# A change to a kernel

A Trainium2 kernel in raw Bass. Each change is traced through the code before it is run; then its result is given, and at the end why.

## The inputs

From the reference program:

~~~python
kernel_name = 'mk_prb_d1_jaxref_r8_6e9a6e'
~~~

The reference program's inputs, by name, type and shape:

~~~text
L0_attn_x: float32 [16, 256, 256]
L0_attn_wq: float32 [256, 256]
L0_attn_wk: float32 [256, 256]
L0_attn_wv: float32 [256, 256]
L0_attn_wo: float32 [256, 256]
L0_attn_fq1_w: float32 [16, 16]
L0_attn_fq1_b: float32 [16]
L0_attn_fq2_w: float32 [16, 16]
L0_attn_fq2_b: float32 [16]
L0_attn_fk1_w: float32 [16, 16]
L0_attn_fk1_b: float32 [16]
L0_attn_fk2_w: float32 [16, 16]
L0_attn_fk2_b: float32 [16]
L0_attn_norm_w: float32 [16]
L0_ffn_router_w: float32 [8, 256]
L0_ffn_gate_w: float32 [8, 512, 256]
L0_ffn_up_w: float32 [8, 512, 256]
L0_ffn_down_w: float32 [8, 256, 512]
~~~

## The kernel

This version passes the check below. Parts that the changes do not touch are left out, as marked.

~~~python
from contextlib import ExitStack
import concourse.bass as bass
from concourse import mybir
from concourse.alu_op_type import AluOpType as ALU
F32 = mybir.dt.float32
F32R = mybir.dt.float32r
BF16 = mybir.dt.bfloat16
I32 = mybir.dt.int32
U32 = mybir.dt.uint32
ACT = mybir.ActivationFunctionType
X_AXIS = mybir.AxisListType.X
P = 128
NT = 4096
D = 256
KC = D // P
BLK = 512
NBLK = NT // BLK
TT = BLK // P
DK = 16
HH = P // DK
PAIRS = HH // 2
NE = 8
NI = 512
IC = NI // P
# ... lines 25 to 27 left out
AUG = D + NE
FT = 256
SUB = FT // P
# ... lines 31 to 39 stand in the diff
def pair(p):
    g = p % 2 * 2
    return p // 4, p // 2 % 2, (g, g + 1)
class Chain:
    def __init__(self, eng, sem, base=None):
        self.eng, self.sem, self.base, self.n = eng, sem, base, 0
    def link(self, ins):
        ins.then_inc(self.sem, 1)
        self.n += 1
        self.eng.wait_ge(self.sem, self.n if self.base is None else self.base + self.n)
class TileCounts:
# ... lines 51 to 56 left out
    def load_next(self, e):
        n = self.eng.value_load(self.n_tiles[0:1, bass.ds(e, 1)], min_val=MIN_TILES, max_val=MAX_TILES)
        self.eng.reg_mov(self.following, n)
    def now(self):
        return self.eng.snap(self.present, min_val=MIN_TILES, max_val=MAX_TILES)
    def step(self):
        self.eng.reg_mov(self.present, self.following)
def build(nc, x, wqk_nat, small, wvr, wo, wffn, out):
    ctx = ExitStack()
    with ctx:
        def sb(name, shape, dt=F32):
            return ctx.enter_context(nc.sbuf_tensor(name, shape, dt))
        def ps(name, shape, dt=F32):
            return ctx.enter_context(nc.psum_tensor(name, shape, dt))
# ... lines 71 to 76 left out
        ident = sb("ident", [P, P])
        head_mask = sb("head_mask", [P, HH, DK])
        head_mean = sb("head_mean", [P, P])
        causal = sb("causal", [P, P])
        before = sb("before", [P, P], BF16)
        ones_bf = sb("ones_bf", [P, P], BF16)
        lo_iota = sb("lo_iota", [P, P])
        hi_iota = sb("hi_iota", [P, NT // P])
# ... lines 85 to 91 stand in the diff
        wqk_hi = sb("wqk_hi", [P, 4, KC, D], F32R)
        wqk_lo = sb("wqk_lo", [P, 4, KC, D], F32R)
        wvr_hi = sb("wvr_hi", [P, KC, AUG], F32R)
# ... lines 95 to 98 left out
        w_raw = sb("w_raw", [P, WE])
        w_hi = [sb("w_hi0", [P, WE], F32R)]
        w_lo = [sb("w_lo0", [P, WE], F32R)]
        base = sb("base", [P, TT + 1, NE])
# ... lines 103 to 109 stand in the diff
        ph1 = ExitStack()
        def sb1(name, shape, dt=F32):
            return ph1.enter_context(nc.sbuf_tensor(name, shape, dt))
        xa = sb1("xa", [P, TT, D])
        stats = sb1("stats", [P, TT, 6])
        mv = sb1("mv", [P, TT, 2])
        rstd_x = sb1("rstd_x", [P, TT])
# ... lines 117 to 120 left out
        slot_i = sb1("slot_i", [P, TT, NE], I32)
        lo_i = sb1("lo_i", [P, TT, NE], I32)
        xna = sb1("xna", [P, TT, AUG])
# ... lines 124 to 133 stand in the diff
        s_sb = sb1("s_sb", [P, NS, 4, P])
        sq = sb1("sq", [P, 2, BLK])
        rstd_o = sb1("rstd_o", [P, 2, BLK])
# ... lines 137 to 164 left out
        idx_f = sb2("idx_f", [P, NE, NT // P])
        cnt_i = sb2("cnt_i", [1, NE], I32)
        xg = sb2("xg", [P, SUB, AUG])
        g_idx = sb2("g_idx", [P, SUB], U32)
        gT_hi = sb2("gT_hi", [P, KC, FT], F32R)
        gT_lo = sb2("gT_lo", [P, KC, FT], F32R)
        sg = sb2("sg", [P, IC, FT])
        h = sb2("h", [P, IC, FT])
        h_hi = sb2("h_hi", [P, IC, FT], F32R)
# ... lines 174 to 180 stand in the diff
        kt_banks = [A[0], A[3]]
        wo_banks = [A[2], A[1]]
# ... lines 183 to 192 stand in the diff
                 "gathered xg_free ghi_ok glo_ok gu_ps silu_ok h_free hhi_ok hlo_ok y_ps ya_ok yd_ok "
# ... lines 194 to 200 stand in the diff
         gathered, xg_free, ghi_ok, glo_ok, gu_ps, silu_ok, h_free, hhi_ok, hlo_ok, y_ps, ya_ok, yd_ok,
         wt_ok, scattered_a, scattered_b, pool_gate, dve_gate, pe_gate, act_gate, whi_ok) = [sems[n] for n in names.split()]
        nat = w_raw[:, 0:2 * KC * D].rearrange("p (m c k) -> p m c k", m=2, c=KC)
# ... lines 204 to 210 left out
        def _(sp):
            sp.dma_start(xa[:, :, :], x_blk[0]).then_inc(x_in, DMA)
            sp.dma_start(smalls[:, :], small).then_inc(small_in, DMA)
            sp.dma_start(nat, wqk_nat).then_inc(natural, DMA)
            sp.dma_start(wvr_raw, wvr).then_inc(vo_in, DMA)
            sp.dma_start(wo_raw, wo).then_inc(vo_in, DMA)
# ... lines 217 to 248 left out
        def _(pool):
# ... lines 250 to 267 left out
            g.affine_select(out=head_mask[:, :, :], in_=head_mask[:, :, :], compare_op=ALU.is_ge, fill=0.0,
                            base=DK - 1, pattern=[[DK, HH], [0, DK]], channel_multiplier=-1).then_inc(pool_step, 1)
            pool.wait_ge(pool_step, 11)
            g.tensor_scalar(head_mean[:, :], head_mask[:, :, :].rearrange("p h d -> p (h d)"), 1.0 / DK, None,
                            ALU.mult).then_inc(masks, 1)
# ... lines 273 to 281 left out
                   allow_small_or_imprecise_dtypes=True)
            g.memset(base[:, :, :], 0.0)
# ... lines 284 to 294 stand in the diff
                                ALU.subtract).then_inc(onlo_ok, 1)
            def low_piece(par, c0):
                whi = w_hi[par][:, bass.ds(c0, PW)]
                g.tensor_tensor(w_lo[par][:, bass.ds(c0, PW)], w_raw[:, bass.ds(c0, PW)], whi.bitcast(F32),
                                ALU.subtract).then_inc(wsplit, 1)
            def add_rows():
                for sub, landed in enumerate((scattered_a, scattered_b)):
                    pool.indirect_dma_start(
                        out=out, out_offset=bass.IndirectOffsetOnAxis(ap=s_idx[:, sub:sub + 1], axis=0),
                        in_=ybuf[:, sub, :], in_offset=None, compute_op=ALU.add).then_inc(landed, DMA)
            def add_zeros(n):
                if n == 0:
                    pool.wait_ge(xn_ok, NBLK)
                    pool.wait_ge(yout_free, 2 * DMA)
                    g.iota(s_idx[:, :], pattern=[[P, SUB]], base=0, channel_multiplier=1).then_inc(pool_step, 1)
                    g.memset(ybuf[:, :, :], 0.0).then_inc(pool_step, 1)
                    pool.wait_ge(pool_step, 13)
                else:
                    pool.wait_ge(scattered_a, n * DMA)
                    pool.wait_ge(scattered_b, n * DMA)
                add_rows()
# ... lines 316 to 332 stand in the diff
                first_half(s + 1, False, False)
            second_half(NBLK - 2, False)
# ... lines 335 to 339 left out
            step = pool.alloc_register("pool_steps")
            pool.reg_mov(step, 13)
            def link(ins):
                ins.then_inc(pool_step, 1)
                pool.wait_ge(pool_step, pool.snap(step) + 1)
                pool.reg_add(step, step, 1)
                pool.sem_inc(pool_gate, 1)
            pool.wait_ge(tab_ok, 1)
            pool.wait_ge(table_in, DMA * NBLK)
            done = pool.alloc_register("tiles_done")
            col1 = pool.alloc_register("col1")
# ... lines 351 to 362 stand in the diff
                        in_offset=bass.IndirectOffsetOnAxis(ap=g_idx[:, sub:sub + 1], axis=0)).then_inc(gathered, DMA)
            def scatter():
                n = pool.snap(done)
                pool.wait_ge(scattered_a, (n + 1) * DMA)
# ... lines 367 to 392 stand in the diff
            scatter()
            pool.reg_add(done, done, 1)
            pool.wait_ge(scattered_a, (pool.snap(done) + 1) * DMA)
            pool.wait_ge(scattered_b, (pool.snap(done) + 1) * DMA)
        @block.scalar
        def _(act):
            a = nc.scalar
            a.preload_act_table_set("natural_log_exp_and_others")
            def token_rstd(s):
# ... lines 402 to 404 left out
                a.activation(rstd_x[:, :], ln_x[:, :], ACT.Exp, scale=-0.5).then_inc(rs0_ok, 1)
            def head_rstd(s, half):
                act.wait_ge(ms_ps, 2 * s + half + 1)
                a.activation(ln_o[:, half, :], ms_bank[:, :], ACT.Ln, bias=eps[:, 0:1]).then_inc(ln_o_ok, 1)
                act.wait_ge(ln_o_ok, 2 * s + half + 1)
                a.activation(rstd_o[:, half, :], ln_o[:, half, :], ACT.Exp, scale=-0.5).then_inc(ro_ok, 1)
            def heads_hi(s, half):
                act.wait_ge(on_ok, 2 * s + half + 1)
                a.activation(on_hi[:, half, :], on[:, half, :], ACT.Copy).then_inc(onhi_ok, 1)
            def front(s, banks=xt_banks):
                for c in range(KC):
                    act.wait_ge(xt_ps, KC * s + c + 1)
                    a.activation(xT_hi[:, c, :], banks[c][:, :], ACT.Copy).then_inc(xhi_ok, 1)
            def one_hot_tokens(s):
                act.wait_ge(slot_ok, s + 1)
                a.activation(oh_rhs[:, :, 0, :], oh_hi[:, :, :], ACT.Copy, scale=part[:, 0:1])
                for t in range(TT):
                    e = slice(t * NE, (t + 1) * NE)
                    last = a.activation(oh_rhs[:, e, 1, :], oh_hi[:, e, :], ACT.Copy, scale=tile_no[:, t:t + 1])
# ... lines 424 to 432 stand in the diff
                             scale=DK ** -0.5).then_inc(t2_ok, 1)
            def high_piece(par, c0):
                a.activation(w_hi[par][:, bass.ds(c0, PW)], w_raw[:, bass.ds(c0, PW)], ACT.Copy).then_inc(whi_ok, 1)
            def values_out(s, t):
                act.wait_ge(v_ps, TT * s + (1, 3, 2, 4)[t])
                a.activation(vz[:, t, :, 0:4:3, :], values_banks[t][:, 0:D].rearrange("p (g e d) -> p g e d", e=2, d=DK),
                             ACT.Copy).then_inc(v_ok, 1)
            def keys_by_token(s, half):
                act.wait_ge(kt_ps, 2 * s + half + 1)
                a.activation(k_tok[:, half, :, :].rearrange("p b m -> p (b m)"), kt_banks[half][:, 0:2 * P],
                             ACT.Copy).then_inc(kt_ok, 1)
            def squares(s, half):
                act.wait_ge(pv_ps, 4 * s + 2 * (half + 1))
                a.activation(sq[:, half, :], O[half][:, :], ACT.Square).then_inc(sq_ok, 1)
            def first_half(s, first, last):
# ... lines 448 to 460 left out
                    token_rstd(s + 1)
                if not first:
# ... lines 463 to 468 stand in the diff
                        high_piece(0, piece * PW)
                keys_by_token(s, 1)
                squares(s, 0)
            def second_half(s, last):
                if not last:
                    front(s + 1)
                head_rstd(s, 0)
                if not last:
# ... lines 477 to 483 stand in the diff
                act.wait_ge(fused_ps, f + 1)
                a.activation(wqk_hi[:, f, :, :].rearrange("p c n -> p (c n)"), A[f][:, :], ACT.Copy).then_inc(setup_act, 1)
            act.wait_ge(setup_dve, 1)
# ... lines 487 to 492 stand in the diff
                first_half(s + 1, False, False)
            second_half(NBLK - 2, False)
# ... lines 495 to 501 left out
            done = act.alloc_register("act_tiles")
            act.reg_mov(done, 0)
            wcol = act.alloc_register("act_weight_col")
            act.reg_mov(wcol, 0)
# ... lines 506 to 545 stand in the diff
        def _(dve):
            v = nc.vector
            chain_reg = dve.alloc_register("dve_base")
            dve.reg_mov(chain_reg, 0)
            def norm_stats(s, chain):
                dve.wait_ge(x_in, DMA * s + DMA)
# ... lines 552 to 554 left out
                dve.sem_inc(dve_gate, 1)
# ... lines 556 to 558 left out
                v.tensor_scalar(var_eps[:, :], mv[:, :, 1], LN_EPS, None, ALU.add).then_inc(var_ok, 1)
            def norm_refine(s, chain):
                dve.wait_ge(rs0_ok, s + 1)
                chain.link(v.tensor_tensor(newton[:, :], rstd_x[:, :], rstd_x[:, :], ALU.mult))
# ... lines 563 to 576 stand in the diff
            def logits_out(s, half):
                dve.wait_ge(v_ok, TT * s + 2 * half + 2)
# ... lines 579 to 596 stand in the diff
                v.tensor_tensor(ls[:, :, :], lg[:, :, :], mx[:, :].unsqueeze(2).to_broadcast([P, TT, NE]),
                                ALU.subtract).then_inc(ls_ok, 1)
            def softmax_tail(s, chain):
                dve.wait_ge(ex_ok, s + 1)
                chain.link(v.tensor_reduce(sm[:, :], ex[:, :, :], axis=X_AXIS, op=ALU.add))
# ... lines 602 to 608 stand in the diff
                    v.tensor_tensor(c_gt[:, :, :, :], pf, pe, ALU.is_gt)
                    chain.link(v.tensor_tensor(c_eq[:, :, :, :], pf, pe, ALU.is_equal))
                if step == 1:
                    chain.link(v.tensor_tensor(c_eq[:, :, :, :], c_eq[:, :, :, :],
                                               lower_e[:, :, :].unsqueeze(1).to_broadcast([P, TT, NE, NE]), ALU.mult))
                    chain.link(v.tensor_tensor(c_gt[:, :, :, :], c_gt[:, :, :, :], c_eq[:, :, :, :], ALU.add))
                if step == 2:
                    chain.link(v.tensor_tensor(c_gt[:, :, :, :], c_gt[:, :, :, :], pf, ALU.mult))
# ... lines 617 to 622 stand in the diff
                    dve.wait_ge(rank_ps, s + 1)
                    for t in range(TT):
                        chain.link(v.tensor_tensor(base[:, t + 1, :], base[:, t, :],
                                                   rank_bank[:, TT * NE + t * NE:TT * NE + (t + 1) * NE], ALU.add))
                    v.tensor_tensor(slot[:, :, :], rank_bank[:, 0:TT * NE].rearrange("p (t e) -> p t e", t=TT),
                                    base[:, 0:TT, :], ALU.add).then_inc(rank_ok, 1)
# ... lines 629 to 644 left out
            def one_hot(s, t):
                ins = v.tensor_tensor(oh_lo[:, t * NE:(t + 1) * NE, :], lo_iota[:, :].unsqueeze(1).to_broadcast([P, NE, P]),
# ... lines 647 to 652 left out
            def state(s, half):
                dve.wait_ge(kv_ps, 2 * s + half + 1)
                v.tensor_tensor(kv[:, half, :, :], kt_banks[half][:, 2 * P:4 * P].rearrange("p (n m) -> p n m", n=2),
                                head_mask[:, :, :].rearrange("p h d -> p (h d)").unsqueeze(1).to_broadcast([P, 2, P]),
                                ALU.mult).then_inc(kv_ok, 1)
            def add_residual(s, i):
                if i == 0:
                    dve.wait_ge(xr_in, DMA * s + DMA)
                    dve.wait_ge(yout_free, DMA * s + DMA)
                dve.wait_ge(wo_ps, 2 * s + i + 1)
                v.tensor_tensor(yout[:, 2 * i:2 * i + 2, :], wo_banks[i][:, :].rearrange("p (t d) -> p t d", t=2),
                                xr[:, 2 * i:2 * i + 2, :], ALU.add).then_inc(y_ok, 1)
            def add_indices(s):
                dve.wait_ge(idx_ps, s + 1)
                v.tensor_tensor(idx_acc[:, :, :, :].rearrange("p e a n -> p (e a n)"),
                                idx_bank[:, :], idx_acc[:, :, :, :].rearrange("p e a n -> p (e a n)"),
                                ALU.add).then_inc(idx_ok, 1)
                v.tensor_scalar(tile_no[:, :], tile_no[:, :], float(TT), None, ALU.add)
# ... lines 671 to 724 stand in the diff
                if last:
# ... lines 726 to 734 stand in the diff
            dve.wait_ge(masks, 1)
            for f in range(4):
                v.tensor_tensor(feat[:, f, :].rearrange("p (h d) -> p h d", h=HH), head_mask[:, :, :],
# ... lines 738 to 749 stand in the diff
                tokens_low(0, c, S)
            for f in range(4):
                dve.wait_ge(setup_act, f + 1)
                v.tensor_tensor(wqk_lo[:, f, :, :].rearrange("p c n -> p (c n)"), A[f][:, :],
                                wqk_hi[:, f, :, :].rearrange("p c n -> p (c n)").bitcast(F32),
                                ALU.subtract).then_inc(fused_ok, 1)
            dve.wait_ge(vo_in, 2 * DMA)
# ... lines 757 to 763 left out
            v.tensor_tensor(wo_lo[:, :, :], wo_raw, wo_hi[:, :, :].bitcast(F32), ALU.subtract).then_inc(split_ok, 1)
# ... lines 765 to 782 left out
            add_indices(NBLK - 1)
            dve.wait_ge(idx_ok, NBLK + 1)
# ... lines 785 to 791 stand in the diff
            chain.link(v.memset(n_tiles[:, NE:NE + 1], MIN_TILES))
            chain.link(v.tensor_scalar(n_tiles[:, 0:NE], cnt_i[:, :], MIN_TILES, None, ALU.max))
            v.memset(h[:, :, 0:1], 0.0).then_inc(h_free, IC)
            v.memset(h[:, :, 3:4], 0.0).then_inc(wt_ok, 1)
# ... lines 796 to 798 left out
            done = dve.alloc_register("dve_tiles")
# ... lines 800 to 802 left out
            def tokens_lo(n):
                dve.wait_ge(ghi_ok, n + 1)
                v.tensor_tensor(gT_lo[:, :, :].rearrange("p c t -> p (c t)"), A[0][:, :],
                                gT_hi[:, :, :].rearrange("p c t -> p (c t)").bitcast(F32), ALU.subtract).then_inc(glo_ok, 1)
# ... lines 807 to 846 stand in the diff
        def _(pe):
            mm = nc.tensor.matmul
# ... lines 849 to 852 left out
            def transposes(s, c, banks=xt_banks):
                pe.wait_ge(xn_ok, s + 1)
                for t in range(TT):
                    last = nc.tensor.transpose(banks[c][:, t * P:(t + 1) * P], xna[:, t, c * P:(c + 1) * P], ident[:, :])
                last.then_inc(xt_ps, 1)
# ... lines 858 to 862 left out
            def values_logits(s, t):
                tok = slice(t * P, (t + 1) * P)
                for c in range(KC):
                    o = product(values_banks[t][:, 0:AUG], xT_hi[:, c, tok], xT_lo[:, c, tok],
                                wvr_hi[:, c, :], wvr_lo[:, c, :], KC, c)
                o.then_inc(v_ps, 1)
# ... lines 869 to 893 stand in the diff
                    for b in range(2):
# ... lines 895 to 906 stand in the diff
                pe.wait_ge(sq_ok, 2 * s + half + 1)
                mm(ms_bank[:, :], head_mean[:, :], sq[:, half, :], start=True, stop=True).then_inc(ms_ps, 1)
# ... lines 909 to 917 left out
            def output_projection(s, i):
                pe.wait_ge(onlo_ok, 2 * s + 2)
                for t in (2 * i, 2 * i + 1):
                    tok = slice(t * P, (t + 1) * P)
                    for half in range(2):
                        o = product(wo_banks[i][:, t % 2 * D:(t % 2 + 1) * D], on_hi[:, half, tok], on_lo[:, half, tok],
# ... lines 924 to 932 stand in the diff
                for b in range(2):
                    rhs = vz[:, 2 * b, half * PAIRS:(half + 1) * PAIRS, 0:4:3, :]
                    o = mm(kt_banks[half][:, (2 + b) * P:(3 + b) * P], k_tok[:, half, b, :], rhs, start=True, stop=True)
                o.then_inc(kv_ps, 1)
            def ranks(s):
                pe.wait_ge(sel_ok, s + 1)
                chosen = sel[:, :, :].rearrange("p t e -> p (t e)")
# ... lines 940 to 951 stand in the diff
                    pe.wait_ge(ln_o_ok, 2 * s)
                values_logits(s, 1)
                values_logits(s, 3)
                pe.wait_ge(lg_ok, 2 * s + 1)
# ... lines 956 to 958 left out
                pe.wait_ge(lg_ok, 2 * s + 2)
                project(q_banks[1][1], 1, 1).then_inc(proj_ps, 1)
# ... lines 961 to 963 left out
                project(k_banks[1][0], 2, 1)
                pe.wait_ge(kv_ok, 2 * s + 1)
# ... lines 966 to 972 stand in the diff
                values(s, 1)
                keys_by_token(s, 1)
# ... lines 975 to 1037 left out
            done = pe.alloc_register("pe_tiles")
# ... lines 1039 to 1048 left out
            tiles = TileCounts(pe, n_tiles)
            with pe.Fori(0, NE // 2) as ep:
                for par in range(2):
# ... lines 1052 to 1055 left out
                    with pe.Fori(0, n):
# ... lines 1057 to 1069 left out
                        for ic in range(IC):
                            pe.wait_ge(hlo_ok, t * IC + (ic + 1))
                            w = slice(down0 + ic * D, down0 + (ic + 1) * D)
                            for sub in range(SUB):
                                tok = slice(sub * P, (sub + 1) * P)
# ... lines 1075 to 1106 left out
~~~

## The check

Each version is built for the chip and then run in the instruction-level simulator with its race detector on. The run must end, and the outputs must be finite and agree with the reference within bounds. A version can fail by a data race, a semaphore race, a deadlock, NaN or inf, wrong values, a read of memory that it has not written, or a refusal by the build. The simulator fills memory that was never written with NaN and refuses most reads of bytes that still belong to an earlier tile.

## Change 1, to the kernel above

~~~diff
--- before.py
+++ after.py
@@ -31,9 +31,9 @@
 MAX_TILES = NT // FT
 MIN_TILES = 2
 WE = KC * NI * 2 + IC * D
-PIECES = 4
+PIECES = 8
 PW = WE // PIECES
-NGROUP = 2 * 2 * PAIRS
+NPAIR = 2 * PAIRS
 NS = 8
 LAG = 2
 DMA = 16
@@ -85,7 +85,6 @@
         part = sb("part", [P, 1])
         lower_e = sb("lower_e", [P, NE, NE])
         parity = sb("parity", [P, 2])
-        parity_b = sb("parity_b", [P, 2])
         eps = sb("eps", [P, 1])
         bq2 = sb("bq2", [P, 1])
         smalls = sb("smalls", [P, 4 * DK + 5])
@@ -103,7 +102,7 @@
         from_end = sb("from_end", [P, TT])
         tile_no = sb("tile_no", [P, TT])
         idx_acc = sb("idx_acc", [P, NE, 2, NT // P])
-        idx_all = sb("idx_all", [P, NE * (NT // P)], U32)
+        idx_all = sb("idx_all", [P, NE * (NT // P) + SUB], U32)
         n_tiles = sb("n_tiles", [1, NE + 1], I32)
         ybuf = sb("ybuf", [P, SUB, D])
         s_idx = sb("s_idx", [P, SUB], U32)
@@ -124,10 +123,11 @@
         xT_hi = sb1("xT_hi", [P, KC, BLK], F32R)
         xT_lo = sb1("xT_lo", [P, KC, BLK], F32R)
         t2q = sb1("t2q", [P, 2, BLK])
-        t2k = sb1("t2k", [P, 2, 2, BLK])
+        nmr_x = sb1("nmr_x", [P, TT])
+        t2k = sb1("t2k", [P, 2, BLK])
         q = sb1("q", [P, 2, BLK])
-        kz = sb1("kz", [P, 2, 2, BLK])
-        kf = sb1("kf", [P, 2, 2, P])
+        k = sb1("k", [P, 2, BLK])
+        qz = sb1("qz", [P, 2, 2, BLK])
         k_tok = sb1("k_tok", [P, 2, 2, P])
         kv = sb1("kv", [P, 2, 2, P])
         vz = sb1("vz", [P, TT, 2 * PAIRS, 4, DK])
@@ -174,7 +174,8 @@
         h_lo = sb2("h_lo", [P, IC, FT], F32R)
         w_tok = sb2("w_tok", [P, (NE * MAX_TILES + 1) * SUB * NE])
         A = [ps(f"A{i}", [P, 512]) for i in range(4)]
-        S = [ps(f"S{i}", [P, 512]) for i in range(2)]
+        S_both = ps("S", [P, 2, 512])
+        S = [S_both[:, i, :] for i in range(2)]
         k_banks = [(A[0], A[2]), (A[3], A[0])]
         q_banks = [(A[1], A[3]), (A[2], A[1])]
         values_banks = [A[0], A[1], A[2], A[3]]
@@ -183,10 +184,9 @@
         rank_bank = idx_bank = A[0]
         ms_bank = A[1]
         xt_banks = [A[2], A[0]]
-        scores_banks = S
         O = [ps(f"O{i}", [P, 512]) for i in range(2)]
         names = ("small_in vo_in natural masks counts feat_ok fused_ps fused_ok split_ok setup_dve setup_act "
-                 "x_in xn_ok xt_ps xhi_ok xlo_ok lg_ok proj_ps t2_ok qk_ok v_ps v_ok kf_ok kt_ps kt_ok kv_ps kv_ok "
+                 "x_in xn_ok xt_ps xhi_ok xlo_ok lg_ok proj_ps t2_ok qk_ok qz_ok xstat_ok v_ps v_ok kt_ps kt_ok kv_ps kv_ok "
                  "s_ps s_ok pv_ps sq_ok ms_ps ro_ok var_ok rs0_ok ln_x_ok ln_o_ok on_ok onhi_ok onlo_ok wo_ps xr_in yout_free y_ok "
                  "ls_ok ex_ok sel_ok rank_ps rank_ok slot_ok lo_ok oh_ok idx_ps idx_ok w_ok table_in "
                  "dve_step pool_step tab_ok w_in wsplit "
@@ -194,7 +194,7 @@
                  "wt_ok scattered_a scattered_b pool_gate dve_gate pe_gate act_gate whi_ok")
         sems = {n: sem(n) for n in names.split()}
         (small_in, vo_in, natural, masks, counts, feat_ok, fused_ps, fused_ok, split_ok, setup_dve, setup_act,
-         x_in, xn_ok, xt_ps, xhi_ok, xlo_ok, lg_ok, proj_ps, t2_ok, qk_ok, v_ps, v_ok, kf_ok, kt_ps, kt_ok, kv_ps, kv_ok,
+         x_in, xn_ok, xt_ps, xhi_ok, xlo_ok, lg_ok, proj_ps, t2_ok, qk_ok, qz_ok, xstat_ok, v_ps, v_ok, kt_ps, kt_ok, kv_ps, kv_ok,
          s_ps, s_ok, pv_ps, sq_ok, ms_ps, ro_ok, var_ok, rs0_ok, ln_x_ok, ln_o_ok, on_ok, onhi_ok, onlo_ok, wo_ps, xr_in, yout_free, y_ok,
          ls_ok, ex_ok, sel_ok, rank_ps, rank_ok, slot_ok, lo_ok, oh_ok, idx_ps, idx_ok, w_ok, table_in,
          dve_step, pool_step, tab_ok, w_in, wsplit,
@@ -284,11 +284,6 @@
             g.memset(idx_acc[:, :, :, :], 0.0)
             g.memset(vz[:, :, :, :, :], 0.0).then_inc(counts, 1)
             g.memset(yout[:, 0, 0:1], 0.0).then_inc(yout_free, DMA)
-            def first_keys(s, half):
-                pool.wait_ge(qk_ok, 6 * s + (2, 6)[half])
-                first = [kz[:, half, par, :].rearrange("p (b c m) -> p b c m", b=2, c=2)[:, :, 0, :]
-                         for par in range(2)]
-                g.tensor_tensor(kf[:, half, :, :], first[0], first[1], ALU.add).then_inc(kf_ok, 1)
             def outputs_low(s, half):
                 pool.wait_ge(onhi_ok, 2 * s + half + 1)
                 g.tensor_tensor(on_lo[:, half, :], on[:, half, :], on_hi[:, half, :].bitcast(F32),
@@ -316,17 +311,13 @@
             def first_half(s, first, last):
                 if not first:
                     outputs_low(s - 1, 1)
-                first_keys(s, 1)
                 if last:
                     for piece in range(PIECES):
                         pool.wait_ge(whi_ok, piece + 1)
                         low_piece(0, piece * PW)
                     add_zeros(0)
             def second_half(s, last):
-                if not last:
-                    first_keys(s + 1, 0)
                 outputs_low(s, 0)
-            first_keys(0, 0)
             first_half(0, True, False)
             with pool.Fori(0, NBLK - 2) as s:
                 second_half(s, False)
@@ -351,12 +342,13 @@
             col2 = pool.alloc_register("col2")
             for r in (done, col1, col2):
                 pool.reg_mov(r, 0)
-            def gather(col):
+            def next_index(col):
+                link(g.tensor_copy(g_idx[:, :], idx_all[:, bass.ds(pool.snap(col, min_val=0, max_val=NE * (NT // P)), SUB)]))
+            def gather():
                 n = pool.snap(done)
                 pool.wait_ge(xg_free, n + 1)
                 pool.wait_ge(wt_ok, n + 1)
                 pool.sem_inc(pool_gate, 1)
-                link(g.tensor_copy(g_idx[:, :], idx_all[:, bass.ds(col, SUB)]))
                 for sub in range(SUB):
                     pool.indirect_dma_start(
                         out=xg[:, sub, :], out_offset=None, in_=table,
@@ -367,26 +359,34 @@
                 pool.wait_ge(scattered_b, (n + 1) * DMA)
                 pool.sem_inc(pool_gate, 1)
                 link(g.tensor_copy(s_idx[:, :], idx_all[:, bass.ds(pool.snap(col2, min_val=0, max_val=NE * (NT // P) - SUB), SUB)]))
-                pool.wait_ge(ya_ok, n)
-                pool.wait_ge(yd_ok, n)
-                pool.sem_inc(pool_gate, 1)
-                add_rows()
+                for sub, (scaled, landed) in enumerate(((ya_ok, scattered_a), (yd_ok, scattered_b))):
+                    pool.wait_ge(scaled, n)
+                    pool.sem_inc(pool_gate, 1)
+                    pool.indirect_dma_start(
+                        out=out, out_offset=bass.IndirectOffsetOnAxis(ap=s_idx[:, sub:sub + 1], axis=0),
+                        in_=ybuf[:, sub, :], in_offset=None, compute_op=ALU.add).then_inc(landed, DMA)
             pool.wait_ge(yout_free, DMA * (NBLK + 1))
+            link(g.memset(idx_all[:, NE * (NT // P):], 0))
+            next_index(pool.snap(done))
             tiles = TileCounts(pool, n_tiles)
             with pool.Fori(0, NE) as e:
                 n = tiles.now()
                 tiles.load_next(e + 1)
                 with pool.Fori(0, n) as j:
                     col = pool.snap(e * (NT // P) + j * SUB)
-                    gather(col)
+                    gather()
                     with pool.If(pool.snap(done) > LAG - 1):
                         scatter()
                     pool.sem_inc(pool_gate, 1)
                     pool.reg_add(done, done, 1)
                     pool.reg_mov(col2, col1)
                     pool.reg_mov(col1, col)
+                    pool.wait_ge(gathered, pool.snap(done) * (SUB * DMA))
+                    pool.sem_inc(pool_gate, 1)
+                    next_index(col + SUB)
+                next_index(e * (NT // P) + NT // P)
                 tiles.step()
-            gather(0)
+            gather()
             scatter()
             pool.reg_add(done, done, 1)
             pool.reg_mov(col2, col1)
@@ -424,9 +424,22 @@
                 last.then_inc(oh_ok, 1)
             def keys2(s, half):
                 act.wait_ge(proj_ps, 4 * s + (1, 4)[half])
+                a.activation(t2k[:, half, :], k_banks[half][1][:, :], ACT.Identity,
+                             bias=smalls[:, 4 * DK + 3:4 * DK + 4]).then_inc(t2_ok, 1)
+            def norm_apply(s, first=False):
+                act.wait_ge(xstat_ok, s + 1)
+                if not first:
+                    act.wait_ge(table_in, DMA * s)
+                    act.wait_ge(xt_ps, KC * s)
+                for t in range(TT):
+                    last = a.activation(xna[:, t, 0:D], xa[:, t, :], ACT.Identity, bias=nmr_x[:, t:t + 1],
+                                        scale=rstd_x[:, t:t + 1])
+                last.then_inc(xn_ok, 1)
+            def queries_masked(s, half):
+                act.wait_ge(qk_ok, 4 * s + half + 2)
                 for par in range(2):
-                    a.activation(t2k[:, half, par, :], k_banks[half][1][:, :], ACT.Identity, bias=parity_b[:, par:par + 1],
-                                 scale=parity[:, par:par + 1]).then_inc(t2_ok, 1)
+                    last = a.activation(qz[:, half, par, :], q[:, half, :], ACT.Copy, scale=parity[:, par:par + 1])
+                last.then_inc(qz_ok, 1)
             def queries2(s, half):
                 act.wait_ge(proj_ps, 4 * s + half + 2)
                 a.activation(t2q[:, half, :], q_banks[half][1][:, :], ACT.Identity, bias=bq2[:, 0:1],
@@ -463,6 +476,9 @@
                     one_hot_tokens(s - 1)
                 queries2(s, 1)
                 keys2(s, 1)
+                queries_masked(s, 1)
+                if not last:
+                    norm_apply(s + 1)
                 if last:
                     act.wait_ge(w_in, DMA)
                     for piece in range(PIECES):
@@ -477,7 +493,10 @@
                     keys2(s + 1, 0)
                     queries2(s + 1, 0)
                 heads_hi(s, 0)
+                if not last:
+                    queries_masked(s + 1, 0)
             token_rstd(0)
+            norm_apply(0, True)
             for f in range(4):
                 if f == 2:
                     front(0, S)
@@ -487,6 +506,7 @@
             act.wait_ge(counts, 1)
             keys2(0, 0)
             queries2(0, 0)
+            queries_masked(0, 0)
             first_half(0, True, False)
             with act.Fori(0, NBLK - 2) as s:
                 second_half(s, False)
@@ -506,40 +526,48 @@
             def tokens_hi(n):
                 act.wait_ge(xg_free, n + 2)
                 a.activation(gT_hi[:, :, :].rearrange("p c t -> p (c t)"), A[0][:, :], ACT.Copy).then_inc(ghi_ok, 1)
+            def token_weights(n):
                 a.activation(w_tok[:, bass.ds(n * (SUB * NE), SUB * NE)].rearrange("p (a e) -> p a e", a=SUB),
                              xg[:, :, D:AUG], ACT.Copy).then_inc(wt_ok, 1)
             def outputs_a(t):
                 act.wait_ge(y_ps, t * SUB + 1)
                 act.wait_ge(scattered_a, (t + 2) * DMA)
+                act.wait_ge(wt_ok, t + 2)
                 c = act.snap(wcol, min_val=0, max_val=NE * MAX_TILES * SUB * NE)
                 a.activation(ybuf[:, 0, :], O[0][:, 0:D], ACT.Copy, scale=w_tok[:, bass.ds(c, 1)]).then_inc(ya_ok, 1)
-            def tile(e):
+            def tile(e, split=False):
                 t = act.snap(done, min_val=0, max_val=NE * MAX_TILES - 1)
+                outputs_a(t)
+                if split:
+                    act.wait_ge(w_in, (e + 2) * DMA)
+                    act.sem_inc(act_gate, 1)
+                    high_piece(1 - e_par, 0)
+                    high_piece(1 - e_par, PW)
                 for ic in range(IC):
                     act.wait_ge(gu_ps, t * IC + (ic + 1))
                     a.activation(sg[:, ic, :], bank_gu(ic)[:, 0:FT], ACT.Silu).then_inc(silu_ok, 1)
+                    if split:
+                        high_piece(1 - e_par, (2 + ic) * PW)
+                    if ic == IC - 1:
+                        tokens_hi(t + 1)
                     act.wait_ge(h_free, t * IC + (ic + 1 + IC))
                     a.activation(h_hi[:, ic, :], h[:, ic, :], ACT.Copy).then_inc(hhi_ok, 1)
-                    if ic == 1:
-                        outputs_a(t)
-                tokens_hi(t + 1)
+                token_weights(t + 1)
+                if split:
+                    high_piece(1 - e_par, 6 * PW)
+                    high_piece(1 - e_par, 7 * PW)
                 act.reg_mov(wcol, t * (SUB * NE) + e)
                 act.reg_add(done, done, 1)
             tokens_hi(0)
+            token_weights(0)
             tiles = TileCounts(act, n_tiles)
             with act.Fori(0, NE // 2) as ep:
-                for par in range(2):
+                for e_par in range(2):
                     n = tiles.now()
-                    tiles.load_next(ep * 2 + (par + 1))
-                    act.wait_ge(w_in, (ep * 2 + (par + 2)) * DMA)
-                    act.sem_inc(act_gate, 1)
-                    for piece in range(PIECES // 2):
-                        high_piece(1 - par, piece * PW)
-                    tile(ep * 2 + par)
-                    for piece in range(PIECES // 2, PIECES):
-                        high_piece(1 - par, piece * PW)
+                    tiles.load_next(ep * 2 + (e_par + 1))
+                    tile(ep * 2 + e_par, True)
                     with act.Fori(1, n):
-                        tile(ep * 2 + par)
+                        tile(ep * 2 + e_par)
                     tiles.step()
             outputs_a(act.snap(done, min_val=0, max_val=NE * MAX_TILES))
         @block.vector
@@ -563,14 +591,7 @@
                 chain.link(v.tensor_tensor(newton[:, :], newton[:, :], var_eps[:, :], ALU.mult))
                 chain.link(v.tensor_scalar(newton[:, :], newton[:, :], -0.5, 1.5, ALU.mult, ALU.add))
                 chain.link(v.tensor_tensor(rstd_x[:, :], rstd_x[:, :], newton[:, :], ALU.mult))
-            def norm_apply(s, first=False):
-                if not first:
-                    dve.wait_ge(table_in, DMA * s)
-                    dve.wait_ge(xt_ps, KC * s)
-                for t in range(TT):
-                    last = v.tensor_scalar(xna[:, t, 0:D], xa[:, t, :], mv[:, t, 0:1], rstd_x[:, t:t + 1],
-                                           ALU.subtract, ALU.mult)
-                last.then_inc(xn_ok, 1)
+                v.scalar_tensor_tensor(nmr_x[:, :], mv[:, :, 0], -1.0, rstd_x[:, :], ALU.mult, ALU.mult).then_inc(xstat_ok, 1)
             def tokens_low(s, c, banks=xt_banks):
                 dve.wait_ge(xhi_ok, KC * s + c + 1)
                 v.tensor_tensor(xT_lo[:, c, :], banks[c][:, :], xT_hi[:, c, :].bitcast(F32), ALU.subtract).then_inc(xlo_ok, 1)
@@ -579,18 +600,18 @@
                 v.tensor_copy(lg[:, half, :], values_banks[half][:, D:AUG])
                 v.tensor_copy(lg[:, half + 2, :], values_banks[half + 2][:, D:AUG]).then_inc(lg_ok, 1)
             def queries(s, half):
-                dve.wait_ge(t2_ok, 6 * s + half + 3)
+                dve.wait_ge(t2_ok, 4 * s + half + 2)
                 v.scalar_tensor_tensor(q[:, half, :], q_banks[half][0][:, :], smalls[:, 4 * DK:4 * DK + 1], t2q[:, half, :],
                                        ALU.add, ALU.mult).then_inc(qk_ok, 1)
             def keys(s, half):
-                for par in range(2):
-                    dve.wait_ge(t2_ok, 6 * s + (1, 5)[half] + par)
-                    v.scalar_tensor_tensor(kz[:, half, par, :], k_banks[half][0][:, :], smalls[:, 4 * DK + 2:4 * DK + 3],
-                                           t2k[:, half, par, :], ALU.add, ALU.mult).then_inc(qk_ok, 1)
-            def masked_scores(s, i):
-                dve.wait_ge(s_ps, NGROUP * s + i + 1)
-                v.tensor_tensor(s_sb[:, i % NS, :, :], scores_banks[i % 2][:, :].rearrange("p (n c) -> p n c", n=4),
-                                causal[:, :].unsqueeze(1).to_broadcast([P, 4, P]), ALU.mult).then_inc(s_ok, 1)
+                dve.wait_ge(t2_ok, 4 * s + (1, 4)[half])
+                v.scalar_tensor_tensor(k[:, half, :], k_banks[half][0][:, :], smalls[:, 4 * DK + 2:4 * DK + 3],
+                                       t2k[:, half, :], ALU.add, ALU.mult).then_inc(qk_ok, 1)
+            def masked_scores(s, p):
+                dve.wait_ge(s_ps, 2 * NPAIR * s + 2 * p + 2)
+                v.tensor_tensor(s_sb[:, 2 * p % NS:2 * p % NS + 2, :, :].rearrange("p a n c -> p (a n) c"),
+                                S_both[:, :, :].rearrange("p a (n c) -> p (a n) c", n=4),
+                                causal[:, :].unsqueeze(1).to_broadcast([P, 8, P]), ALU.mult).then_inc(s_ok, 1)
             def softmax_head(s, chain):
                 dve.wait_ge(lg_ok, 2 * s + 2)
                 chain.link(v.tensor_reduce(mx[:, :], lg[:, :, :], axis=X_AXIS, op=ALU.max))
@@ -602,7 +623,7 @@
                 chain.link(v.reciprocal(sm[:, :], sm[:, :]))
                 chain.link(v.tensor_tensor(pr[:, :, :], ex[:, :, :], sm[:, :].unsqueeze(2).to_broadcast([P, TT, NE]),
                                            ALU.mult))
-            def choose(s, step, chain):
+            def choose(s, step, chain, first=False):
                 pf = pr[:, :, :].unsqueeze(2).to_broadcast([P, TT, NE, NE])
                 pe = pr[:, :, :].unsqueeze(3).to_broadcast([P, TT, NE, NE])
                 if step == 0:
@@ -617,6 +638,8 @@
                     chain.link(v.tensor_reduce(cum[:, :, :], c_gt[:, :, :, :], axis=X_AXIS, op=ALU.add))
                     chain.link(v.tensor_scalar(keep[:, :, :], cum[:, :, :], TOP_P, None, ALU.is_le))
                     v.tensor_copy(sel[:, :, :], keep[:, :, :]).then_inc(sel_ok, 1)
+                    if not first:
+                        dve.wait_ge(table_in, DMA * s)
                     v.tensor_tensor(xna[:, :, D:AUG], pr[:, :, :], keep[:, :, :], ALU.mult).then_inc(w_ok, 1)
             def slots(s, step, chain):
                 if step == 0:
@@ -671,54 +694,44 @@
             def first_half(s, first, last, chain):
                 logits_out(s, 0)
                 masked_scores(s, 0)
-                masked_scores(s, 1)
                 if not first:
                     one_hot(s - 1, 2)
                     one_hot(s - 1, 3)
                     head_norm(s - 1, 1, chain)
                 logits_out(s, 1)
-                masked_scores(s, 2)
-                masked_scores(s, 3)
+                masked_scores(s, 1)
                 softmax_head(s, chain)
                 if not last:
                     norm_stats(s + 1, chain)
                 softmax_tail(s, chain)
-                masked_scores(s, 4)
-                masked_scores(s, 5)
+                masked_scores(s, 2)
                 state(s, 0)
                 queries(s, 1)
                 if not last:
                     norm_refine(s + 1, chain)
                 choose(s, 0, chain)
-                masked_scores(s, 6)
-                masked_scores(s, 7)
+                masked_scores(s, 3)
                 keys(s, 1)
                 choose(s, 1, chain)
-                choose(s, 2, chain)
-                masked_scores(s, 8)
-                masked_scores(s, 9)
+                choose(s, 2, chain, first)
+                masked_scores(s, 4)
                 if not first:
                     add_residual(s - 1, 0)
                     add_residual(s - 1, 1)
                 slots(s, 0, chain)
-                if not last:
-                    norm_apply(s + 1)
-                masked_scores(s, 10)
-                masked_scores(s, 11)
+                masked_scores(s, 5)
                 state(s, 1)
                 if not first:
                     add_indices(s - 1)
             def second_half(s, last, chain):
                 if not last:
                     slots(s, 1, chain)
-                masked_scores(s, 12)
-                masked_scores(s, 13)
+                masked_scores(s, 6)
                 if not last:
                     for c in range(KC):
                         tokens_low(s + 1, c)
                     one_hot(s, 0)
-                masked_scores(s, 14)
-                masked_scores(s, 15)
+                masked_scores(s, 7)
                 head_norm(s, 0, chain)
                 if not last:
                     keys(s + 1, 0)
@@ -726,9 +739,9 @@
                     slots(s, 1, chain)
                     one_hot(s, 0)
                     head_norm(s, 1, chain)
+                if not last:
+                    queries(s + 1, 0)
                 one_hot(s, 1)
-                if not last:
-                    queries(s + 1, 0)
             chain = Chain(dve, dve_step, None)
             norm_stats(0, chain)
             dve.wait_ge(small_in, DMA)
@@ -738,12 +751,9 @@
                                 smalls[:, f * DK:(f + 1) * DK].unsqueeze(1).to_broadcast([P, HH, DK]),
                                 ALU.mult).then_inc(feat_ok, 1)
             norm_refine(0, chain)
-            norm_apply(0, True)
             for par in range(2):
                 last = v.tensor_reduce(parity[:, par:par + 1], head_mask[:, par:HH:2, 0:1].rearrange("p h d -> p d h"),
                                        axis=X_AXIS, op=ALU.add)
-            chain.link(last)
-            v.tensor_scalar(parity_b[:, :], parity[:, :], smalls[:, 4 * DK + 3:4 * DK + 4], None, ALU.mult)
             v.tensor_scalar(bq2[:, :], smalls[:, 4 * DK + 1:4 * DK + 2], DK ** -0.5, None,
                             ALU.mult).then_inc(setup_dve, 1)
             for c in range(KC):
@@ -785,7 +795,7 @@
             dve.wait_ge(table_in, DMA * NBLK)
             chain.link(v.scalar_tensor_tensor(idx_f[:, :, :], idx_acc[:, :, 1, :], float(P), idx_acc[:, :, 0, :],
                                               ALU.mult, ALU.add))
-            v.tensor_copy(idx_all[:, :], idx_f[:, :, :].rearrange("p e n -> p (e n)"))
+            v.tensor_copy(idx_all[:, 0:NE * (NT // P)], idx_f[:, :, :].rearrange("p e n -> p (e n)"))
             chain.link(v.tensor_scalar(cum[0:1, 0, :], base[0:1, 0, :], float(FT - 1), None, ALU.add))
             chain.link(v.tensor_copy(cnt_i[:, :], cum[0:1, 0, :]))
             chain.link(v.tensor_scalar(cnt_i[:, :], cnt_i[:, :], FT.bit_length() - 1, None, ALU.arith_shift_right))
@@ -807,40 +817,44 @@
             def outputs_b(t):
                 dve.wait_ge(y_ps, t * SUB + 2)
                 dve.wait_ge(scattered_b, (t + 2) * DMA)
-                dve.wait_ge(wt_ok, t + 1)
+                dve.wait_ge(wt_ok, t + 2)
                 c = dve.snap(wcol, min_val=0, max_val=NE * MAX_TILES * SUB * NE - NE)
                 v.tensor_scalar(ybuf[:, 1, :], O[1][:, 0:D], w_tok[:, bass.ds(c + NE, 1)], None, ALU.mult).then_inc(yd_ok, 1)
-            def tile(e):
+            def low_piece(par, piece, n):
+                dve.wait_ge(whi_ok, n + (piece + 1))
+                cols = slice(piece * PW, (piece + 1) * PW)
+                v.tensor_tensor(w_lo[par][:, cols], w_raw[:, cols], w_hi[par][:, cols].bitcast(F32),
+                                ALU.subtract).then_inc(wsplit, 1)
+            def tile(e, split=False):
                 t = dve.snap(done, min_val=0, max_val=NE * MAX_TILES - 1)
+                outputs_b(t)
+                if split:
+                    low_piece(1 - e_par, 0, (e + 1) * PIECES)
+                    low_piece(1 - e_par, 1, (e + 1) * PIECES)
                 for ic in range(IC):
                     dve.wait_ge(silu_ok, t * IC + (ic + 1))
                     v.tensor_tensor(h[:, ic, :], sg[:, ic, :], bank_gu(ic)[:, FT:2 * FT], ALU.mult).then_inc(h_free, 1)
+                    if split:
+                        low_piece(1 - e_par, 2 + ic, (e + 1) * PIECES)
+                    if ic == IC - 1:
+                        tokens_lo(t + 1)
                     dve.wait_ge(hhi_ok, t * IC + (ic + 1))
                     v.tensor_tensor(h_lo[:, ic, :], h[:, ic, :], h_hi[:, ic, :].bitcast(F32),
                                     ALU.subtract).then_inc(hlo_ok, 1)
-                    if ic == 1:
-                        outputs_b(t)
-                tokens_lo(t + 1)
+                if split:
+                    low_piece(1 - e_par, 6, (e + 1) * PIECES)
+                    low_piece(1 - e_par, 7, (e + 1) * PIECES)
                 dve.reg_mov(wcol, t * (SUB * NE) + e)
                 dve.reg_add(done, done, 1)
-            def low_piece(par, c0, n):
-                dve.wait_ge(whi_ok, n)
-                whi = w_hi[par][:, bass.ds(c0, PW)]
-                v.tensor_tensor(w_lo[par][:, bass.ds(c0, PW)], w_raw[:, bass.ds(c0, PW)], whi.bitcast(F32),
-                                ALU.subtract).then_inc(wsplit, 1)
             tokens_lo(0)
             tiles = TileCounts(dve, n_tiles)
             with dve.Fori(0, NE // 2) as ep:
-                for par in range(2):
+                for e_par in range(2):
                     n = tiles.now()
-                    tiles.load_next(ep * 2 + (par + 1))
-                    for piece in range(PIECES // 2):
-                        low_piece(1 - par, piece * PW, ep * (2 * PIECES) + (PIECES * (par + 1) + 1 + piece))
-                    tile(ep * 2 + par)
-                    for piece in range(PIECES // 2, PIECES):
-                        low_piece(1 - par, piece * PW, ep * (2 * PIECES) + (PIECES * (par + 1) + 1 + piece))
+                    tiles.load_next(ep * 2 + (e_par + 1))
+                    tile(ep * 2 + e_par, True)
                     with dve.Fori(1, n):
-                        tile(ep * 2 + par)
+                        tile(ep * 2 + e_par)
                     tiles.step()
             outputs_b(dve.snap(done, min_val=0, max_val=NE * MAX_TILES))
         @block.tensor
@@ -869,25 +883,27 @@
             def scores(s, p, first=False):
                 half, chunk, gs = pair(p)
                 if p == 4:
-                    pe.wait_ge(qk_ok, 6 * s + 6)
+                    pe.wait_ge(qk_ok, 4 * s + 4)
+                if p == 0 or p == 4:
+                    pe.wait_ge(qz_ok, 2 * s + half + 1)
                 if p or not first:
-                    pe.wait_ge(s_ok, NGROUP * s + 2 * p)
-                for n in range(4):
-                    t, par = n // 2 * 2 + chunk, n % 2
+                    pe.wait_ge(s_ok, NPAIR * s + p)
+                for n in range(2):
+                    t = n * 2 + chunk
                     tok = slice(t * P, (t + 1) * P)
                     for b, g in enumerate(gs):
                         rows = slice(32 * g, 32 * g + 32)
-                        last = mm(scores_banks[b][:, n * P:(n + 1) * P], kz[rows, half, par, tok], q[rows, half, tok],
+                        last = mm(S[b][:, n * 2 * P:(n + 1) * 2 * P], k[rows, half, tok], qz[rows, half, :, tok],
                                   start=True, stop=True, tile_position=(32 * g, 0))
-                        if n == 3:
+                        if n == 1:
                             last.then_inc(s_ps, 1)
-            def values(s, k, first=False):
-                half, chunk = k // 2, k % 2
-                if k == 0 and not first:
+            def values(s, quad, first=False):
+                half, chunk = quad // 2, quad % 2
+                if quad == 0 and not first:
                     pe.wait_ge(on_ok, 2 * s - 1)
-                if k == 0:
+                if quad == 0:
                     pe.wait_ge(v_ok, TT * s + 2)
-                if k == 1:
+                if quad == 1:
                     pe.wait_ge(v_ok, TT * s + TT)
                 if chunk == 1:
                     pe.wait_ge(kv_ok, 2 * s + half + 1)
@@ -895,12 +911,12 @@
                         second = slice((2 * b + 1) * P, (2 * b + 2) * P)
                         mm(O[half][:, second], kv[:, half, b, :], q[:, half, second], start=False, stop=True,
                            skip_group_check=True)
-                pe.wait_ge(s_ok, NGROUP * s + PAIRS * (k + 1))
+                pe.wait_ge(s_ok, NPAIR * s + 2 * (quad + 1))
                 for n in range(4):
                     t, par = n // 2 * 2 + chunk, n % 2
                     for g in range(PAIRS):
                         w = vz[:, t, half * PAIRS + g, 2 * par:2 * par + 2, :].rearrange("p a d -> p (a d)")
-                        last = mm(O[half][32 * g:32 * g + 32, t * P:(t + 1) * P], w, s_sb[:, (PAIRS * k + g) % NS, n, :],
+                        last = mm(O[half][32 * g:32 * g + 32, t * P:(t + 1) * P], w, s_sb[:, (PAIRS * quad + g) % NS, n, :],
                                   start=(chunk == 0 and n == 0), stop=True, skip_group_check=True, tile_position=(0, 32 * g))
                 last.then_inc(pv_ps, 1)
             def mean_squares(s, half):
@@ -924,9 +940,10 @@
                                     wo_hi[:, half, :], wo_lo[:, half, :], 2, half)
                 o.then_inc(wo_ps, 1)
             def keys_by_token(s, half):
-                pe.wait_ge(kf_ok, 2 * s + half + 1)
+                pe.wait_ge(qk_ok, 4 * s + (1, 4)[half])
                 for b in range(2):
-                    o = nc.tensor.transpose(kt_banks[half][:, b * P:(b + 1) * P], kf[:, half, b, :], ident[:, :])
+                    tok = slice(2 * b * P, (2 * b + 1) * P)
+                    o = nc.tensor.transpose(kt_banks[half][:, b * P:(b + 1) * P], k[:, half, tok], ident[:, :])
                 o.then_inc(kt_ps, 1)
             def state(s, half):
                 pe.wait_ge(kt_ok, 2 * s + half + 1)
@@ -940,12 +957,12 @@
                 mm(rank_bank[:, 0:TT * NE], before[:, :], chosen, start=True, stop=True)
                 mm(rank_bank[:, TT * NE:2 * TT * NE], ones_bf[:, :], chosen, start=True, stop=True).then_inc(rank_ps, 1)
             def first_half(s, first):
-                pe.wait_ge(qk_ok, 6 * s + 2)
+                pe.wait_ge(qk_ok, 4 * s + 1)
                 if first:
                     pe.wait_ge(split_ok, 2)
                 values_logits(s, 0)
                 values_logits(s, 2)
-                pe.wait_ge(qk_ok, 6 * s + 3)
+                pe.wait_ge(qk_ok, 4 * s + 2)
                 scores(s, 0, first)
                 if not first:
                     mean_squares(s - 1, 1)
@@ -966,7 +983,7 @@
                 project(k_banks[1][1], 3, 1).then_inc(proj_ps, 1)
                 scores(s, 3)
                 if not first:
-                    pe.wait_ge(qk_ok, 6 * s + 4)
+                    pe.wait_ge(qk_ok, 4 * s + 3)
                     output_projection(s - 1, 0)
                     output_projection(s - 1, 1)
                 scores(s, 4)
~~~

### Trace

**1. The hunks in order.**
- Constants: `PIECES` 4→8, so `PW` = 3072/8 = 384; `NPAIR` = 8.
- Buffers: `parity_b`, `kz`, `kf` go; `k`, `qz`, `nmr_x` come; `t2k` halves; `idx_all` grows to 258 columns.
- PSUM: `S_both` [P,2,512], with `S` as views of it.
- Semaphores: `qz_ok`, `xstat_ok` replace `kf_ok`.
- Pool: `first_keys` goes; `next_index` prefetches `g_idx`; the two scatters wait separately.
- ScalarE: `norm_apply`, `queries_masked`, one `keys2` activation, reordered expert `tile`.
- VectorE: `nmr_x`, single `keys`, paired `masked_scores`, a `table_in` wait in `choose`, reordered `tile`.
- TensorE: two N=256 score matmuls per bank, `keys_by_token` from `k`, new `qk_ok` counts.

**2. Space.** `kz` (8 KiB) and `kf` (2 KiB) leave and `t2k` loses 4 KiB. `qz` adds 8 KiB and `k` 4 KiB. The first phase shrinks by about 2 KiB. PSUM remains 4+2+2 = 8 banks.

**3. Do the `t2_ok` and `qk_ok` counts match?** ScalarE's order is `keys2(s,0)`, `queries2(s,0)`, `queries2(s,1)`, `keys2(s,1)`: counts 4s+1 to 4s+4. VectorE waits 1, 2, 3, 4 in that same order of roles. It increments `qk_ok` in the order key 0, query 0, query 1, key 1. `queries_masked` waits 4s+half+2, which is query 0 or query 1. PE waits 4s+1 for `values_logits`, 4s+2 for scores, 4s+3 before the output projection and 4s+4 for p=4. All agree.

**4. Are the new scores the same numbers?** The old group had t = n//2·2+chunk and par = n%2, four groups of 128 columns. Now `S[b][:, n * 2 * P:(n + 1) * 2 * P]` takes `qz[rows, half, :, tok]`, [32,2,128], so the column group is 2n+par and t is 2n+chunk: the identical layout. Masking q rather than k by `parity` leaves each product the same. N=256 fits a bank. Each bank gets one row tile per call, since b picks g or g+1, and the next call waits `s_ok`.

**5. `s_ps` and `s_ok`.** Each call increments `s_ps` twice, at n==1. For p=0 VectorE waits 16s+2; for p=7, 16s+16. Its one increment per pair makes `s_ok` 8s+p+1. Before p, PE waits 8s+p, so both banks have been read. `values(quad)` waits 8s+2(quad+1), covering pairs 2·quad and 2·quad+1, which are slots 4·quad to 4·quad+3 modulo 8. For p=4 slots 0,1 are rewritten, as old groups 8 and 9 did at the same place in PE's order. One VectorE read spanning two banks is legal: the Trainium skill's advanced details page allows a multi-bank PSUM read.

**6. Reuse of `q`, `qz`, `k`.** Can `queries(s+1,0)` overwrite `q[:,0]` while `values(s,1)` reads it? It follows `head_norm(s,0)`, which needs the norm of the finished O[0]; squares waited `pv_ps` 4s+2. ScalarE's masking read precedes `qz_ok`, then scores, then `s_ps`, then VectorE. `qz[:,0]` for s+1 is written after `qk_ok` 4s+6, behind `masked_scores(s,7)`. `k[:,0]` is rewritten after `state(s,0)`, whose `kv_ps` follows the transposes. Half 1 is closed by `state(s-1,1)` and `head_norm(s-1,1)`.

**7. The moved normalisation.** `nmr_x` = -mean·rstd, and Identity gives x·rstd - mean·rstd. The final Newton operation is linked before `nmr_x` reads `rstd_x`, and `xstat_ok` then releases ScalarE. A later `norm_refine` waits `rs0_ok`, from an ACTIVATE issued after the previous `norm_apply`; the skill's ScalarE queue is strict FIFO. Columns D:AUG are rewritten by `choose`, which for s>0 now has `dve.wait_ge(table_in, DMA * s)`, replacing the protection that `norm_apply` gave. The transition from `w_ok` to `xn_ok` still holds, since the logits came through the transposes of `xna`.

**8. Can that wait deadlock?** In `first_half(s)`, ScalarE stops for table block s. That needs `w_ok(s)`, whose path is scores 3, `keys(s,1)` and `choose`. Their ScalarE inputs, `queries2`, `keys2` and the masks among them, were issued earlier. Scores 4 needs `qz_ok` 2s+2, also earlier. The SP lines are left out, but `table_in` for that block was already awaited by the old `norm_apply(s+1)`.

**9. Setup.** `parity` loses its link because `parity_b`, its VectorE reader, is gone. `bq2` follows on the same queue and increments `setup_dve`, awaited before `keys2(0,0)`. `smalls` was awaited by VectorE before that.

**10. `g_idx` prefetch.** First trip: index column 0 is copied, gather uses it, `done` becomes 1, and `gathered` must reach 32 before the next copy. Both 16-counts are then full. A middle trip takes col+2. After expert e the copy at 32(e+1) overrides; after e=7 that is 256, the zero columns 256:258, set by the linked `memset`. No access exceeds 258. Does `idx_all` exist by the first copy? The printed guard is `tab_ok`. The incrementing line is left out, but `n_tiles`, which `TileCounts` reads, is written after `idx_all` on VectorE.

**11. Expert tiles, weights first.** `wt_ok` starts at 1; `token_weights(0)` makes 2, and tile t ends at t+3. `outputs_a(t)` needs t+2: met. Gather t+2 waits t+3, after `token_weights(t+1)` has read `xg`. `outputs_a(t)` needs `scattered_a` (t+2)·16; Pool's scatter t waits only `ya_ok` t, given in tile t-1. No cycle.

**12. Pieces.** Expert e waits `w_in` (e+2)·16; `whi_ok` runs 8(e+1)+1 to 8(e+1)+8, matching VectorE's `n + (piece + 1)`. Pieces 0 and 1 are columns below 768. Down columns begin at 2048, reached by piece 5 at ic=3, after `gu_ps` of the present tile, which PE's tile order puts after the previous tile's down products. VectorE's low piece has the high piece issued before the `h_hi` it then waits for.

**13. `tokens_hi(t+1)` before `h_hi(3)`.** It waits `xg_free` t+3, from PE's transposes of tile t+1. If PE did those after the products waiting for `hlo_ok` of ic 3, this would hang. That call stands in left-out lines; it is not decidable from print. A place ahead of the down loop makes it sound. All gate/up reads of `gT_hi` are finished at that point by `gu_ps` 4t+4.

**14. Weighing.** No printed line shows a fault. The riskiest printed access is ScalarE's write of `xna` beside the table DMA, closed by `act.wait_ge(table_in, DMA * s)` and `act.wait_ge(xt_ps, KC * s)`. The leftover risk is a hang at the early `tokens_hi`, then a race on unseen guards. The forecast is a pass.

Verdict before the run: it passes the check (chance of passing: 74 in 100).

### Result

The version passed the check. It also gave the right result on a Trainium2 chip.

## Why change 1 passed

A near version failed with a data race:

~~~text
RaceCondition: Single-core race (core 0)
READ(w_tok) without proper synchronization with prior op WRITE(w_tok) which is Activation instruction #302, but this READ is only synchronized with Activation instructions through #301.
Prior Instruction I-769 : ACT Activation out=[dt.float32@w_tok_set:[[2064, 128], [1, 16]]] in=[dt.float32@xg_set+256:[[528, 128], [264, 2], [1, 8]], 0, 1, 0] func=ActivationFunctionType.Copy  update:S[wt_ok]++1
[cut]
~~~

From that version to this one:

~~~diff
--- before.py
+++ after.py
@@ -818,5 +818,5 @@
                 dve.wait_ge(y_ps, t * SUB + 2)
                 dve.wait_ge(scattered_b, (t + 2) * DMA)
-                dve.wait_ge(wt_ok, t + 1)
+                dve.wait_ge(wt_ok, t + 2)
                 c = dve.snap(wcol, min_val=0, max_val=NE * MAX_TILES * SUB * NE - NE)
                 v.tensor_scalar(ybuf[:, 1, :], O[1][:, 0:D], w_tok[:, bass.ds(c + NE, 1)], None, ALU.mult).then_inc(yd_ok, 1)
~~~

The place that could most easily break is the output step, moved to the head of each expert tile. Before, `outputs_b(t)` ran at `ic == 1`, after `hhi_ok` waits. ScalarE issues those copies after `tokens_hi(0)`, which then wrote `w_tok`, so `dve.wait_ge(wt_ok, t + 1)` sufficed.

Now `outputs_b(0)` precedes every `hhi_ok` wait. `wt_ok` is 1 after VectorE's own memset of `h`, and `token_weights(0)` makes it 2. At t = 0, `wcol` still holds its start value, evidently 0 (its setup is left out), so the read is column 8, inside the 16 columns that `token_weights(0)` writes. A wait for 1 is met by the memset alone; `t + 2` demands 2.

For t ≥ 1 the weights read belong to tile t-1, whose write brings the count to t+1, so only the first trip needed more. The near version differs in this wait alone. Its message names a `w_tok` write of 16 columns with no printed offset, incrementing `wt_ok`: likely `token_weights(0)`, with `outputs_b(0)` as the reader. The deciding rule, from code and message: a wait that a seed increment alone can meet does not order a read after its writer; unless another wait covers the read, it must wait for the count the writer's own increment produces.

The trace in hindsight. Step 11 came nearest: "`outputs_a(t)` needs t+2: met" has the right count. But it speaks of ScalarE, the engine that writes `w_tok` and that has its own `act.wait_ge(wt_ok, t + 2)`; the cross-engine wait in `outputs_b` at t = 0 was not examined.

Step 11 is false in "waits only `ya_ok` t": `scatter` also waits `scattered_a` and `scattered_b` for (n+1)·16 and, before its second DMA, `yd_ok`. The two scattered counts are met by earlier row-adding DMAs and `yd_ok` t by `outputs_b(t-1)` in tile t-1, so no cycle follows.

Step 12 ("PE's tile order") and step 10 (the increment of `tab_ok`) rested on left-out lines. Step 13 left a hang open; the simulator and chip runs both ended with right results, so that doubt is settled.

To carry over. When a consumer is moved ahead of waits that covered it indirectly, recount its own wait for the first trip, including any seed increment of that semaphore, against the increment made by the actual writer.
